# A change to a kernel

A Trainium2 kernel in Tile for eight cores. Each change is traced through the code before it is run; then its result is given, and at the end why.

## The inputs

From the reference program:

~~~python
kernel_name = 'mk_seq_postln_d1_jaxref_r8_f053d9'
~~~

The reference program's inputs, by name, type and shape, before any split over the cores:

~~~text
L0_attn_q: bfloat16 [4, 512, 128]
L0_attn_Wq: bfloat16 [128, 128]
L0_attn_Wk: bfloat16 [128, 128]
L0_attn_Wv: bfloat16 [128, 128]
L0_attn_Wo: bfloat16 [128, 128]
L0_attn_bo: bfloat16 [128]
L0_ffn_Wqkv: bfloat16 [6, 128, 3072]
L0_ffn_q_scale: bfloat16 [6, 64]
L0_ffn_k_scale: bfloat16 [6, 64]
L0_ffn_Wo: bfloat16 [6, 1024, 128]
L0_ffn_ln_g: bfloat16 [6, 128]
L0_ffn_ln_b: bfloat16 [6, 128]
L0_ffn_W1: bfloat16 [6, 128, 682]
L0_ffn_b1: bfloat16 [6, 682]
L0_ffn_W2: bfloat16 [6, 341, 128]
L0_ffn_b2: bfloat16 [6, 128]
~~~

## The kernel

This version passes the check below. Parts that the changes do not touch are left out, as marked.

~~~python
import math
import ml_dtypes
import numpy as np
from concourse import bass, mybir
AF = mybir.ActivationFunctionType
ALU = mybir.AluOpType
AX = mybir.AxisListType
F32 = mybir.dt.float32
BF16 = mybir.dt.bfloat16
BF = ml_dtypes.bfloat16
PSUM = bass.MemoryType.PSUM
NL = 6
DI = 341
def input_shard_spec():
    return {}
def _slopes():
    start = 2.0 ** (-(2.0 ** (-(math.log2(16) - 3))))
    return [start * start**i for i in range(16)]
def _rotary(n, centre):
    half = np.arange(0, 64, 2, dtype=np.float64)
    inv = 1.0 / 10000.0 ** (half / 64)
    t = np.arange(n, dtype=np.float64) - centre
    fr = np.concatenate([inv, inv])[:, None] * t[None, :]
    base = (half + 0.4 * 64) / (1.4 * 64)
    base = np.concatenate([base, base])
    sc = base[:, None] ** (t[None, :] / 16.0)
    return np.cos(fr), np.sin(fr), sc
# ... lines 28 to 45 left out
def slow_path(tc, ins, out):
# ... lines 47 to 49 left out
    with (
        tc.tile_pool(name="z_c", bufs=1) as cp,
        tc.tile_pool(name="z_w", bufs=1) as wp,
        tc.tile_pool(name="z_t", bufs=1) as sp,
        tc.tile_pool(name="z_p", bufs=1, space=PSUM) as pp,
    ):
        ldc = nc.sync.dma_start
        rot = cp.tile([64, 4, 512], F32, name="z_rot")
        ldc(out=rot[:], in_=cd["s_rot"][:, :, :])
        perm = cp.tile([64, 64], F32, name="z_perm")
        ldc(out=perm[:], in_=cd["s_perm"][:, :])
        rel = cp.tile([128, 4, 512], F32, name="z_rel")
        ldc(out=rel[:], in_=cd["s_rel"][:, :].rearrange("(a p) j -> p a j", p=128))
        msk = cp.tile([128, 4, 512], F32, name="z_msk")
        ldc(out=msk[:], in_=cd["s_msk"][:, :].rearrange("(a p) j -> p a j", p=128))
        idf = cp.tile([128, 128], F32, name="z_idf")
        ldc(out=idf[:], in_=cd["s_id"][:, :])
        idb = cp.tile([128, 128], BF16, name="z_idb")
        nc.vector.tensor_copy(idb[:], idf[:])
        avg = cp.tile([128, 128], F32, name="z_avg")
        nc.vector.memset(avg[:], 1.0 / 128)
        ones = cp.tile([64, 64], F32, name="z_one")
        nc.vector.memset(ones[:], 1.0)
        eps = cp.tile([128, 1], F32, name="z_eps")
        nc.vector.memset(eps[:], 1e-5)
        lnb = cp.tile([128, 1], F32, name="z_lnb")
        nc.vector.memset(lnb[:], 0.5 * 20 * math.log(2.0))
        x = cp.tile([128, 512], F32, name="z_x")
        x1 = cp.tile([128, 512], F32, name="z_x1")
        xb = cp.tile([128, 512], BF16, name="z_xb")
        xs = cp.tile([128, 512], F32, name="z_xs")
        att = cp.tile([128, 4, 1024], BF16, name="z_att")
        att_t = cp.tile([128, 8, 512], BF16, name="z_attT")
        v = cp.tile([128, 4, 1024], BF16, name="z_v")
        def psum(i, shape=(128, 512), dt=F32):
            return pp.tile(list(shape), dt, name="z_ps%d" % i)
        def layer_norm(src, dst, g=None, b=None):
            mu = psum(0)
            nc.tensor.matmul(mu[:], avg[:], src[:], start=True, stop=True)
            d = sp.tile([128, 512], F32, name="z_d")
            nc.vector.tensor_tensor(d[:], src[:], mu[:], op=ALU.subtract)
            sq = sp.tile([128, 512], F32, name="z_sq")
# ... lines 92 to 94 left out
            r = sp.tile([128, 512], F32, name="z_r")
# ... lines 96 to 102 left out
        def attention(qt, kt, h, dh, tab, coef):
            for a in range(4):
                s_ps = psum(2)
                nc.tensor.matmul(s_ps[:], qt[:, a * 128 : (a + 1) * 128], kt[:], start=True, stop=True)
                s = sp.tile([128, 512], F32, name="z_s")
                nc.vector.scalar_tensor_tensor(s[:], tab[:, a, :], coef, s_ps[:], op0=ALU.mult, op1=ALU.add)
                m = sp.tile([128, 1], F32, name="z_m")
                nc.vector.reduce_max(m[:], s[:], axis=AX.X, negate=True)
                p = sp.tile([128, 512], BF16, name="z_pr")
                l = sp.tile([128, 1], F32, name="z_l")
                nc.scalar.activation(p[:], s[:], AF.Exp, bias=m[:], accum_out=l[:])
                pt_ps = psum(3, (128, 4, 128), BF16)
                for c in range(4):
                    nc.tensor.transpose(pt_ps[:, c, :], p[:, c * 128 : (c + 1) * 128], idb[:])
                pt = sp.tile([128, 4, 128], BF16, name="z_pt")
                nc.vector.tensor_copy(pt[:], pt_ps[:])
                o = psum(4, (128, 64))
                for c in range(4):
                    nc.tensor.matmul(
                        o[:, :dh], pt[:, c, :], v[:, c, h * dh : (h + 1) * dh], start=c == 0, stop=c == 3
                    )
                rl = sp.tile([128, 1], F32, name="z_rl")
                nc.vector.reciprocal(rl, l[:])
                nc.vector.tensor_scalar(att[:, a, h * dh : (h + 1) * dh], o[:, :dh], rl, None, op0=ALU.mult)
        def project_out(w, nch):
            for c in range(nch):
                for a in range(4):
                    t = psum(5, (128, 128), BF16)
                    nc.tensor.transpose(t[:], att[:, a, c * 128 : (c + 1) * 128], idb[:])
                    nc.vector.tensor_copy(att_t[:, c, a * 128 : (a + 1) * 128], t[:])
            y = psum(6)
            for c in range(nch):
                nc.tensor.matmul(y[:], w[:, c, :], att_t[:, c, :], start=c == 0, stop=c == nch - 1)
            return y
        def shifted(src, dst):
            nc.vector.tensor_copy(dst[0:64, :], src[0:64, :])
            nc.vector.tensor_copy(dst[64:128, 1:512], src[64:128, 0:511])
            nc.vector.memset(dst[64:128, 0:1], 0.0)
        with tc.For_i(0, 4, 1) as b:
            xin = wp.tile([128, 4, 128], BF16, name="z_xin")
# ... lines 143 to 152 left out
            for n in ("Wq", "Wk", "Wv", "Wo"):
                wl = wp.tile([128, 1, 128], BF16, name="z_l0" + n)
# ... lines 155 to 157 left out
                wt = wp.tile([128, 1, 128], BF16, name="z_l0t" + n)
                nc.vector.tensor_copy(wt[:, 0, :], t[:])
                w4.append(wt)
            bo = wp.tile([128, 1], BF16, name="z_bo")
            nc.sync.dma_start(out=bo[:], in_=ins["L0_attn_bo"][:].rearrange("(p o) -> p o", o=1))
            bof = wp.tile([128, 1], F32, name="z_bof")
# ... lines 164 to 168 left out
            for h in range(16):
                qk = []
                for n in range(2):
                    ps = psum(n)
                    nc.tensor.matmul(ps[:8, :], w4[n][:, 0, h * 8 : h * 8 + 8], xb[:], start=True, stop=True)
                    t = sp.tile([8, 512], BF16, name="z_q%d" % n)
# ... lines 175 to 181 left out
            with tc.For_i(0, NL, 1) as i:
                lw = lambda n: ins["L0_ffn_" + n]
                wqkv = wp.tile([128, 3072], BF16, name="z_wqkv")
                nc.sync.dma_start(out=wqkv[:], in_=lw("Wqkv")[bass.ds(i, 1), :, :].rearrange("o p c -> p (o c)"))
                wo = wp.tile([128, 8, 128], BF16, name="z_wo")
# ... lines 187 to 189 left out
                w1 = wp.tile([128, 2 * DI], BF16, name="z_w1")
                nc.sync.dma_start(out=w1[:], in_=lw("W1")[bass.ds(i, 1), :, :].rearrange("o p c -> p (o c)"))
                w2 = wp.tile([128, 3, 128], BF16, name="z_w2")
# ... lines 193 to 197 left out
                vb = wp.tile([128, 16], BF16, name="z_vb")
                nc.vector.memset(vb[:], 0.0)
                def col(k, name, o, n):
                    nc.sync.dma_start(
                        out=vb[:n, k : k + 1], in_=lw(name)[bass.ds(i, 1), o : o + n].rearrange("o p -> p o")
                    )
# ... lines 204 to 211 left out
                vf = wp.tile([128, 16], F32, name="z_vf")
# ... lines 213 to 225 left out
                for h in range(16):
                    qk = []
                    for n in range(2):
# ... lines 229 to 231 left out
                        qr = sp.tile([64, 512], F32, name="z_qr")
                        nc.scalar.activation(qr[:], ps[:64, :], AF.Copy)
                        sq = sp.tile([64, 512], F32, name="z_q2")
# ... lines 235 to 237 left out
                        r = sp.tile([64, 512], F32, name="z_qn")
# ... lines 239 to 246 left out
                        t1 = sp.tile([64, 512], F32, name="z_t1")
                        nc.vector.tensor_tensor(t1[:], pr[:64, :], rot[:, 2 * n + 1, :], op=ALU.mult)
                        nc.vector.tensor_tensor(qr[:], qr[:], rot[:, 2 * n, :], op=ALU.mult)
                        t = sp.tile([64, 512], F32, name="z_qq%d" % n)
# ... lines 251 to 262 left out
                for c, (o, n) in enumerate(cs):
                    g_ps = psum(0)
                    nc.tensor.matmul(g_ps[:n, :], w1[:, DI + o : DI + o + n], xb[:], start=True, stop=True)
                    g = sp.tile([128, 512], F32, name="z_g")
# ... lines 267 to 269 left out
                    hm = sp.tile([128, 512], BF16, name="z_h%d" % c)
# ... lines 271 to 280 left out
            res = sp.tile([128, 4, 128], BF16, name="z_res")
# ... lines 282 to 288 left out
def _slope8(h):
    return 2.0 ** (-0.5 * (h - 2))
def _hi_lo(v):
    hi = np.asarray(v, np.float64).astype(BF).astype(np.float64)
    return hi, (np.asarray(v, np.float64) - hi).astype(BF).astype(np.float64)
def fast_consts():
# ... lines 295 to 297 left out
    avg = np.full((128, 128), 1.0 / 128)
    diag = np.concatenate([np.eye(128) * 2.0 ** (1 - m) for m in range(9)], 1)
    t1 = -2.0 * np.maximum(i[:, None] - i[None, :], 0)
    t2 = -2.0 * np.maximum(i[None, :] - i[:, None], 0)
    tt = []
    for t in (t1, t2):
        hi, lo = _hi_lo(t * math.sqrt(2.0))
        tt += [t, hi, lo]
    qtab = np.zeros((128, 4, 256))
    ktab = np.zeros((2, 128, 4, 512))
    pos = np.arange(256)
    for h in range(16):
        hg, g = divmod(h, 4)
        hi, lo = _hi_lo(_slope8(h))
        r = 32 * g + 8
        for n, v in enumerate((pos, pos, hi, lo, hi, lo)):
            qtab[r + n, hg, :] = v
        for half in range(2):
            sg = 1.0 if half == 0 else -1.0
            al = np.concatenate([np.full(128, -1.0), np.full(128, 1.0), np.full(256, sg)])
            be = -al * np.concatenate([pos, pos])
            ga = np.concatenate([np.zeros(256), np.full(256, -256.0)])
            for n, v in enumerate((al * hi, al * lo, be, be, ga, ga)):
                ktab[half, r + n, hg, :] = v
    blk = np.zeros((128, 8, 32))
    selr = np.zeros((128, 8, 128))
    oneh = np.zeros((128, 8, 32))
    oneh[:, 0, 8:] = 1.0
    for j in range(8):
        oneh[:, j, j] = 1.0
    for n in range(2):
        for pp in range(4):
            for par in range(2):
                r = 8 * n + 2 * pp + par
                blk[64 * par : 64 * par + 64, 4 * n + pp, r] = 1.0
                for g in range(2):
                    selr[32 * g + r, 4 * n + pp, 64 * par : 64 * par + 64] = 1.0
    perm = np.zeros((128, 128))
    for par in range(2):
        for d in range(32):
            perm[64 * par + d + 32, 64 * par + d] = -1.0
            perm[64 * par + d, 64 * par + d + 32] = 1.0
    c, s, sc = _rotary(290, 145)
    rot = np.stack([np.concatenate([a, a], 0) for a in (c * sc, s * sc, c / sc, s / sc)], 1)
    msk = np.zeros((2, 128, 2, NQ))
    j = np.arange(128)[:, None]
    q = np.arange(NQ)[None, :]
    bad = (j < q) | (j > q + 32)
    msk[:, :, :, :] = np.where(bad, -1e30, 0.0)[None, :, None, :]
    msk[0, :, 0, :] = np.where(bad | ((j < 34) & (q >= 2)), -1e30, 0.0)
    lnb = np.zeros((128, 1))
    for r in range(128):
        lnb[r] = (13 if r % 32 < 8 else 10) * math.log(2.0)
    flat = lambda a: np.asarray(a).reshape(128, -1)
    early = np.concatenate([flat(a) for a in (iden, cm, avg, qtab, diag, np.stack(tt, 1))], 1).astype(BF)
    late = np.concatenate([flat(a) for a in (perm, blk, selr, oneh, rot)], 1).astype(BF)
    half = np.concatenate([ktab.reshape(2, 128, -1), msk.reshape(2, 128, -1)], 2).astype(BF)
    flag = np.stack([np.zeros((128, 1)), np.ones((128, 1))]).astype(np.float32)
    return early, late, half, flag, lnb.astype(np.float32)
NQ, NK = 87, 119
STAGES, SKEW = 10, 1
OWN = (2, 1, 2)
WIN = (0, 86, 171)
KCH = ((0, 86), (86, 171), (171, 290))
CH = ((0, 128), (128, 128), (256, 85))
SET_LN_EXP = "natural_log_exp_and_others"
def kernel(tc, ins, outs):
    nc = tc.nc
    out = outs[0]
    with tc.tile_pool(name="keep", bufs=1) as keep:
        flag = fast_path(tc, ins, out, keep)
        bad = nc.values_load(flag[0:1, 0:1], min_val=0, max_val=1 << 20)
    with tc.If(bad > 0):
        slow_path(tc, ins, out)
def fast_path(tc, ins, out, keep):
    nc = tc.nc
    V, A, P, T = nc.vector, nc.scalar, nc.gpsimd, nc.tensor
# ... lines 375 to 380 left out
    flag = keep.tile([1, 1], mybir.dt.int32, name="badflag")
    with (
        tc.tile_pool(name="c", bufs=1) as cp,
        tc.tile_pool(name="w", bufs=3) as wp,
        tc.tile_pool(name="t", bufs=2) as sp,
        tc.tile_pool(name="s", bufs=3) as st,
        tc.tile_pool(name="m", bufs=2) as mt,
        tc.tile_pool(name="psw", bufs=3, space=PSUM) as pw,
        tc.tile_pool(name="psn", bufs=2, space=PSUM) as pn,
    ):
        pid = nc.sync.partition_id()
        half = pid % 2
        bat = pid // 2
        pid_v = nc.vector.partition_id()
        slot = (pid_v // 2) * 2
        xt = cp.tile([128, 4, 128], BF16, name="xt")
        q_in = ins["L0_attn_q"]
        nc.sync.dma_start(
            out=xt[:, 0:2, :], in_=q_in[bass.ds(bat, 1), bass.ds(half * 256, 256), :].rearrange("o (a p) c -> p (o a) c", p=128)
        )
        nc.sync.dma_start(
            out=xt[:, 2:4, :], in_=q_in[bass.ds(bat, 1), bass.ds(256 - half * 256, 256), :].rearrange("o (a p) c -> p (o a) c", p=128)
        )
        wst = cp.tile([128, 4, 128], BF16, name="wst")
        for n, k in enumerate(("Wq", "Wk", "Wv", "Wo")):
            nc.scalar.dma_start(out=wst[:, n, :], in_=ins["L0_attn_" + k][:, :])
        early = cp.tile([128, early_np.shape[1]], BF16, name="early")
        nc.scalar.dma_start(out=early[:, 0:384], in_=early_d[:, 0:384])
        nc.scalar.dma_start(out=early[:, 384:], in_=early_d[:, 384:])
        hc = cp.tile([128, half_np.shape[2]], BF16, name="hc")
        nc.sync.dma_start(out=hc[:], in_=half_d[bass.ds(half, 1), :, :].rearrange("o p c -> p (o c)"))
        fl = cp.tile([128, 1], F32, name="fl")
        nc.sync.dma_start(out=fl[:], in_=flag_d[bass.ds(half, 1), :, :].rearrange("o p c -> p (o c)"))
        late = cp.tile([128, late_np.shape[1]], BF16, name="late")
        nc.sync.dma_start(out=late[:], in_=late_d[:, :])
        vst = cp.tile([31, 128], BF16, name="vst")
        f = lambda n: ins["L0_ffn_" + n]
        nc.sync.dma_start(out=vst[0:6, :], in_=f("ln_g")[:, :])
        nc.sync.dma_start(out=vst[6:12, :], in_=f("ln_b")[:, :])
        nc.sync.dma_start(out=vst[12:18, :], in_=f("b2")[:, :])
        for d in range(2):
            nc.sync.dma_start(out=vst[18:24, 64 * d : 64 * d + 64], in_=f("q_scale")[:, :])
            nc.sync.dma_start(out=vst[24:30, 64 * d : 64 * d + 64], in_=f("k_scale")[:, :])
        nc.sync.dma_start(out=vst[30:31, :], in_=ins["L0_attn_bo"][:].rearrange("(o c) -> o c", o=1))
        lnb = cp.tile([128, 1], F32, name="lnb")
        nc.sync.dma_start(out=lnb[:], in_=lnb_d[:, :])
        brow = cp.tile([1, NL, 2, 384], BF16, name="brow")
        P.memset(brow[:], 0.0)
        nc.sync.dma_start(
            out=brow[:, :, :, 0:DI], in_=f("b1")[:, :].rearrange("(o l) (s c) -> o l s c", o=1, s=2)
        )
        wqkv, wo, w1, w2 = [], [], [], []
        for l in range(NL):
            a = wp.tile([128, 3072], BF16, name="wqkv")
            nc.sync.dma_start(out=a[:], in_=f("Wqkv")[l])
            b = wp.tile([128, 8, 128], BF16, name="wo")
            nc.sync.dma_start(out=b[:], in_=f("Wo")[l].rearrange("(a p) c -> p a c", p=128))
            c = wp.tile([128, 2, 384], BF16, name="w1")
            P.memset(c[:, :, DI:384], 0.0)
            nc.sync.dma_start(out=c[:, :, 0:DI], in_=f("W1")[l].rearrange("p (s c) -> p s c", s=2))
            d = wp.tile([128, 3, 128], BF16, name="w2")
            nc.sync.dma_start(out=d[:, 0:2, :], in_=f("W2")[l, 0:256, :].rearrange("(a p) c -> p a c", p=128))
            nc.sync.dma_start(out=d[0:85, 2, :], in_=f("W2")[l, 256:341, :])
            wqkv.append(a)
            wo.append(b)
            w1.append(c)
            w2.append(d)
        e = 0
        def take(t, n, shape=None):
            nonlocal e
            v = t[:, e : e + n]
            e += n
            return v if shape is None else v.rearrange("p (a b) -> p a b", a=shape)
        iden, cm, avg = take(early, 128), take(early, 128), take(early, 128)
        qtab = take(early, 1024, 4)
        diag = take(early, 9 * 128, 9)
        ttab = take(early, 6 * 128, 6)
        e = 0
        perm = take(late, 128)
        blk = take(late, 256, 8)
        selr = take(late, 1024, 8)
        oneh = take(late, 256, 8)
        rot = take(late, 4 * 290, 4)
        e = 0
        ktab = take(hc, 2048, 4)
        mask = take(hc, 2 * NQ, 2)
        eps = cp.tile([128, 1], F32, name="eps")
        V.memset(eps[:], 1e-5)
        shift0 = cp.tile([128, 1], F32, name="shift0")
        V.memset(shift0[:], -20.0)
        back = cp.tile([128, 1], F32, name="back")
        V.memset(back[:], -28 * math.log(2.0))
        ones = cp.tile([1, 128], BF16, name="ones")
        V.memset(ones[:], 1.0)
        smax = cp.tile([128, NQ], F32, name="smax")
        P.memset(smax[:], 0.0)
        smin = cp.tile([128, NQ], F32, name="smin")
        P.memset(smin[:], 0.0)
        bad = cp.tile([128, 4], F32, name="bad")
        every = [cp.tile([128, 8, 34], BF16, name="every%d" % l) for l in range(NL)]
        gath = cp.tile([128, 8, 258], BF16, name="gath")
        def wide(name="wide"):
            return pw.tile([128, 2, 512], F32, name="wide")
        def narrow():
            return pn.tile([128, 512], F32, name="narrow")
        last_act = [None]
        def ln_exp_table():
            ins_ = A.preload_act_table_set(SET_LN_EXP)
            return ins_
        def copy(eng, o, i):
            if eng is A:
                A.activation(o, i, AF.Copy)
            else:
                eng.tensor_copy(o, i)
        def track(src):
            P.tensor_tensor(smax[0:64, :], smax[0:64, :], src, op=ALU.add)
            low = st.tile([64, NQ], F32, name="low")
            P.tensor_scalar(low[:], src, 2.0**-34, None, op0=ALU.is_lt)
            P.tensor_tensor(smin[0:64, :], smin[0:64, :], low[:], op=ALU.add)
        def plain_ln(src, dst):
            xb_ = sp.tile([128, 256], BF16, name="ln_xb")
# ... lines 502 to 504 left out
            d = sp.tile([128, 256], F32, name="ln_d")
            V.tensor_tensor(d[:], src, mu[:, :256], op=ALU.subtract)
            sq = sp.tile([128, 256], BF16, name="ln_sq")
# ... lines 508 to 510 left out
            r = sp.tile([128, 256], F32, name="ln_r")
            A.activation(r[:], var[:, :256], AF.Ln, bias=eps[:])
            A.activation(r[:], r[:], AF.Exp, scale=-0.5)
            V.tensor_tensor(dst, d[:], r[:], op=ALU.mult)
        with tc.collective(
            replica_groups=[list(range(8))], shared_outs=[t[:] for t in every] + [gath[:]], sems=NL + 1
        ) as cc:
            ln_exp_table()
# ... lines 519 to 522 left out
            xb = cp.tile([128, 512], BF16, name="xb")
            V.tensor_copy(xb[:], tpb[:, 0:512])
            x0 = cp.tile([128, 256], F32, name="x0")
# ... lines 526 to 530 left out
            wpad = cp.tile([128, 2, 4, 4, 32], BF16, name="wpad")
# ... lines 532 to 537 left out
            wvo = cp.tile([128, 2, 128], BF16, name="wvo")
# ... lines 539 to 542 left out
            vec = cp.tile([128, 31], F32, name="vec")
            A.activation(vec[:], tvb[:, 0:31], AF.Copy)
            def wp_of(n, hg):
                return wpad[:, n, hg, :, :].rearrange("p g d -> p (g d)")
            q0 = cp.tile([128, 4, 256], BF16, name="q0")
# ... lines 548 to 554 left out
            k0 = cp.tile([128, 4, 512], BF16, name="k0")
# ... lines 556 to 560 left out
            v0 = cp.tile([128, 4, 16, 9], BF16, name="v0")
# ... lines 562 to 568 left out
            o0 = pn.tile([128, 2, 16, 16], F32, name="narrow")
            isq = 8**-0.5
            for hg in range(4):
                for gp in range(2):
                    p0 = sp.tile([128, 2, 4, 256], BF16, name="p0")
# ... lines 574 to 607 left out
                    for s in range(2):
                        h = 4 * hg + 2 * gp + s
                        for qt in range(2):
                            for kt in range(4):
                                T.matmul(
# ... lines 613 to 616 left out
                                    stop=kt == 3,
                                    skip_group_check=True,
                                )
            sum0 = sp.tile([128, 2, 16], F32, name="sum0")
# ... lines 621 to 625 left out
            rec0 = sp.tile([128, 2, 16], F32, name="rec0")
            V.reciprocal(rec0[:], sum0[:])
            a0 = sp.tile([128, 2, 16, 8], BF16, name="a0")
# ... lines 629 to 635 left out
            at = sp.tile([128, 256], BF16, name="at")
# ... lines 637 to 639 left out
            xp = sp.tile([128, 256], F32, name="xp")
            V.scalar_tensor_tensor(xp[:], y0[:, :256], vec[:, 30:31], x0[:], op0=ALU.add, op1=ALU.add)
            x1 = cp.tile([128, 256], F32, name="x1")
            plain_ln(xp[:], x1[:])
            def layer_tiles():
                xs = [st.tile([128, NK], BF16, name="xs%d" % s) for s in range(3)]
                X = [st.tile([128, NQ], F32, name="X%d" % s) for s in range(3)]
                P.memset(xs[0][64:128, 0:1], 0.0)
                return xs, X
            def halo(l, xs0, X0):
                cc.wait_inc(cc.sems[l], 16, acquire=[every[l][:]])
                hal = st.tile([128, 34], F32, name="hal")
                V.tensor_scalar(
                    hal[:], every[l][:, bass.ds(slot, 1), :].rearrange("p o f -> p (o f)"), fl[:], None, op0=ALU.mult
                )
                V.tensor_copy(xs0[0:64, 0:34], hal[0:64, :])
                V.tensor_copy(xs0[64:128, 1:35], hal[64:128, :])
                P.tensor_copy(X0[:, 0:2], hal[:, 32:34])
            def send(l, snd):
                cc.remote_dma_broadcast_einops(every[l][:], snd, remote_sem=cc.sems[l], repeat="R p f -> S p R f")
            snd = st.tile([128, 34], BF16, name="snd")
            V.tensor_copy(snd[:], x1[:, 222:256])
            send(0, snd[:])
            xs, X = layer_tiles()
            V.tensor_copy(xs[0][0:64, 34:119], x1[0:64, 0:85])
            V.tensor_copy(xs[0][64:128, 35:119], x1[64:128, 0:84])
            V.tensor_copy(xs[1][0:64, :], x1[0:64, 52:171])
            V.tensor_copy(xs[1][64:128, :], x1[64:128, 51:170])
            V.tensor_copy(xs[2][0:64, :], x1[0:64, 137:256])
            V.tensor_copy(xs[2][64:128, :], x1[64:128, 136:255])
            P.tensor_copy(X[0][:, 2:87], x1[:, 0:85])
            P.tensor_copy(X[1][:], x1[:, 84:171])
            P.tensor_copy(X[2][:], x1[:, 169:256])
            halo(0, xs[0], X[0])
            dds = []
            for l in range(NL):
                d = cp.tile([128, 2, 2, 128], BF16, name="dd%d" % l)
                for n in range(2):
                    c = 18 + 6 * n + l
                    P.tensor_scalar(d[:, n, 0, :], iden, vec[:, c : c + 1], None, op0=ALU.mult)
                    P.tensor_scalar(d[:, n, 1, :], perm, vec[:, c : c + 1], None, op0=ALU.mult)
                dds.append(d)
            def cols(name, n):
                size = {"raw0": 8 * NQ, "sq0": 8 * NQ, "u0": 16 * NQ, "rsb0": 8 * NQ}.get(name, 16 * NK if name == "u1" else 8 * NK)
                return mt.tile([128, size], BF16, name=name)[:, :n]
            def qk_stage(l, s, xw, kf, res):
                dd = dds[l]
                c0, c1 = KCH[s]
# ... lines 688 to 690 left out
                )
                order = (1, 0) if s == 2 else (0, 1)
                big = max(NQ, c1 - c0)
                us, sqs = {}, {}
                for k, n in enumerate(order):
                    _, x0_, nt, rc0 = span[n]
                    w = wide()
                    for p in range(8):
                        b, pp = divmod(p, 4)
                        T.matmul(
                            w[:, b, pp * nt : pp * nt + nt],
                            wqkv[l][:, n * 1024 + p * 128 : n * 1024 + p * 128 + 128],
                            xw[:, x0_ : x0_ + nt],
                            start=True,
                            stop=True,
# ... lines 706 to 710 left out
                    if n == 0:
                        P.tensor_tensor(sq, raw, raw, op=ALU.mult)
                    else:
                        V.tensor_tensor(sq, raw, raw, op=ALU.mult)
                    for t in range(2):
                        V.tensor_tensor(
                            u[:, t, :, :],
                            raw,
                            rot[:, 2 * n + t, rc0 : rc0 + nt].unsqueeze(1).broadcast_to([128, 8, nt]),
                            op=ALU.mult,
                        )
                    sqs[n] = sq
                    us[n] = u
                    yield
                ss = narrow()
                for k, n in enumerate(order):
                    nt = span[n][2]
                    for p in range(8):
                        g, pp = divmod(p, 4)
                        T.matmul(
                            ss[32 * g : 32 * g + 32, :nt],
                            blk[:, 4 * n + pp, :],
                            sqs[n][:, p, :],
                            start=k == 0 and pp == 0,
                            stop=True,
                            skip_group_check=True,
                        )
                rl = st.tile([64, NK], F32, name="rl")[:, :big]
                V.tensor_scalar(rl, ss[0:64, :big], 1e-24, None, op0=ALU.max)
                A.activation(rl, rl, AF.Ln, scale=2.0**20)
                rb = st.tile([64, NK], BF16, name="rb")[:, :big]
                A.activation(rb, rl, AF.Exp, scale=-0.5, bias=lnb[0:64, :])
                res["vt"] = v_stage(l, s, xw)
                yield
                for n in order:
                    _, x0_, nt, rc0 = span[n]
                    w = wide()
                    for pp in range(4):
                        for g in range(2):
                            T.matmul(
                                w[:, g, pp * nt : pp * nt + nt],
                                selr[32 * g : 32 * g + 32, 4 * n + pp, :],
                                rb[32 * g : 32 * g + 32, :nt],
                                start=True,
# ... lines 755 to 758 left out
                    A.activation(rsb, w[:, :, : 4 * nt], AF.Copy)
                    w = wide()
                    for t in range(2):
                        for b in range(2):
                            T.matmul(
                                w[:, b, : 4 * nt],
                                dd[:, n, t, :],
                                us[n][:, t, 4 * b : 4 * b + 4, :].rearrange("p a t -> p (a t)"),
                                start=t == 0,
                                stop=t == 1,
                            )
                    if n == 0:
                        qf = res["qf"] = st.tile([128, 8, nt], BF16, name="qf")
                        dst = qf[:].rearrange("p (b a) t -> p b a t", b=2)
                    else:
                        dst = kf[:, :, c0:c1].rearrange("p (b a) t -> p b a t", b=2)
                    V.tensor_tensor(
                        dst,
# ... lines 777 to 779 left out
                    )
                    yield
            def v_stage(l, s, xw):
                vt = mt.tile([128, 1024], BF16, name="vt")
                w = wide()
                for b in range(2):
                    T.matmul(
                        w[0:NK, b, :], xw[:], wqkv[l][:, 2048 + b * 512 : 2560 + b * 512], start=True, stop=True
                    )
                V.tensor_copy(vt[0:NK, :].rearrange("p (b c) -> p b c", b=2), w[0:NK, :, :])
                return vt
            def attention(l, s, kf, res):
                qf, vt = res["qf"], res["vt"]
                pt = mt.tile([128, 2, 2, 4, NQ], BF16, name="pt")
                mk = mask[:, 0 if s == 0 else 1, :].unsqueeze(1).broadcast_to([128, 4, NQ])
                sm = narrow()
                for ph in range(2):
                    w = wide()
                    for par in range(2):
                        T.matmul(
                            w[0:NK, par, : 4 * NQ].rearrange("p (a q) -> p a q", a=4),
                            iden[:, 0:NK],
                            mk,
                            start=True,
                            stop=True,
                            skip_group_check=True,
                        )
                    for pp in range(4):
                        for par in range(2):
                            r = 64 * par
                            T.matmul(
                                w[0:NK, par, pp * NQ : pp * NQ + NQ],
                                kf[r : r + 64, 4 * ph + pp, WIN[s] : WIN[s] + NK],
                                qf[r : r + 64, 4 * ph + pp, :],
                                start=False,
                                stop=True,
                                skip_group_check=True,
                                tile_position=(r, 0),
                            )
                    A.activation(
                        pt[0:NK, ph, :, :, :].rearrange("p a b q -> p a (b q)"), w[0:NK, :, : 4 * NQ], AF.Exp
                    )
                    for pp in range(4):
                        for par in range(2):
                            j = 2 * pp + par
                            T.matmul(
                                sm[32 * ph : 32 * ph + 32, :NQ],
                                oneh[0:NK, j, :],
                                pt[0:NK, ph, par, pp, :],
                                start=j == 0,
                                stop=True,
                                skip_group_check=True,
                            )
                    yield
                smf = st.tile([64, NQ], F32, name="smf")
                V.tensor_copy(smf[:], sm[0:64, :NQ])
                track(smf[:])
                lr = st.tile([64, NQ], F32, name="lr")
                A.activation(lr[:], smf[:], AF.Ln, scale=2.0**-28)
                rb = st.tile([64, NQ], BF16, name="rbo")
                A.activation(rb[:], lr[:], AF.Exp, scale=-1.0, bias=back[0:64, :])
                o = wide()
                for p in range(8):
                    ph, pp = divmod(p, 4)
                    for par in range(2):
                        r = 64 * par
                        T.matmul(
                            o[r : r + 64, ph, pp * NQ : pp * NQ + NQ],
                            vt[0:NK, p * 128 + r : p * 128 + r + 64],
                            pt[0:NK, ph, par, pp, :],
                            start=True,
                            stop=True,
                            skip_group_check=True,
                        )
                ob = mt.tile([128, 2, 4 * NQ], BF16, name="ob")
                A.activation(ob[:], o[:, :, : 4 * NQ], AF.Copy)
                yield
                w = wide()
                for pp in range(4):
                    for g in range(2):
                        T.matmul(
                            w[:, g, pp * NQ : pp * NQ + NQ],
                            selr[32 * g : 32 * g + 32, pp, :],
                            rb[32 * g : 32 * g + 32, :],
                            start=True,
                            stop=True,
                            tile_position=(32 * g, 0),
                        )
                on = mt.tile([128, 2, 4 * NQ], BF16, name="on")
                V.tensor_tensor(on[:], ob[:], w[:, :, : 4 * NQ], op=ALU.mult)
                y = narrow()
                for p in range(8):
                    b, pp = divmod(p, 4)
                    T.matmul(
                        y[:, :NQ], wo[l][:, p, :], on[:, b, pp * NQ : pp * NQ + NQ], start=p == 0, stop=p == 7
                    )
                res["y"] = y
            def feed_forward(l, s, res, Xs, nxs, nX):
                y = res["y"]
                o = OWN[s]
                m = NQ - o
                ys = st.tile([128, 86], BF16, name="ys")[:, : m]
                V.tensor_tensor(ys[0:64, :], y[0:64, o:NQ], Xs[0:64, o:NQ], op=ALU.add)
                V.tensor_tensor(ys[64:128, :], y[64:128, o - 1 : NQ - 1], Xs[64:128, o - 1 : NQ - 1], op=ALU.add)
                Y = st.tile([128, 86], F32, name="Y")[:, : m]
                V.tensor_tensor(Y[:], y[:, o:NQ], Xs[:, o:NQ], op=ALU.add)
                yield
                dps = narrow()
                T.matmul(dps[:, :m], cm, ys[:], start=True, stop=True)
                sq = st.tile([128, 86], BF16, name="fsq")[:, : m]
                A.activation(sq[:], dps[:, :m], AF.Square)
                var = narrow()
                T.matmul(var[:, :m], avg, sq[:], start=True, stop=True)
                r = st.tile([128, 86], F32, name="fr")[:, : m]
                A.activation(r[:], var[:, :m], AF.Ln, bias=eps[:])
                A.activation(r[:], r[:], AF.Exp, scale=-0.5)
                xn = st.tile([128, 86], BF16, name="xn")[:, : m]
                V.tensor_tensor(xn[:], dps[:, :m], r[:], op=ALU.mult)
                xg = st.tile([128, 86], BF16, name="xg")[:, : m]
                V.tensor_scalar(xg[:], xn[:], vec[:, l : l + 1], vec[:, 6 + l : 7 + l], op0=ALU.mult, op1=ALU.add)
                yield
                w = wide()
                for h in (1, 0):
                    for c in range(3):
                        T.matmul(
                            w[:, h, c * m : c * m + m],
                            brow[:, l, h, c * 128 : c * 128 + 128],
                            ones[:, :m],
                            start=True,
                            stop=False,
                        )
                        T.matmul(
                            w[:, h, c * m : c * m + m], w1[l][:, h, c * 128 : c * 128 + 128], xg[:], start=False, stop=True
                        )
                gl = st.tile([128, 3 * 86], BF16, name="gl")[:, : 3 * m]
                last = A.activation(gl[:], w[:, 1, : 3 * m], AF.Gelu)
                if s == 0:
                    with tc.issue_after(last.ins):
                        ln_exp_table()
                hs = st.tile([128, 3 * 86], BF16, name="hs")[:, : 3 * m]
                V.tensor_tensor(hs[:], w[:, 0, : 3 * m], gl[:], op=ALU.mult)
                yield
                y2 = narrow()
                for c, (_, n) in enumerate(CH):
                    T.matmul(
                        y2[:, :m], w2[l][:n, c, :], hs[:n, c * m : c * m + m], start=c == 0, stop=c == 2
                    )
                b2 = vec[:, 12 + l : 13 + l]
                def emit(dst, lo, hi, i0, i1):
                    V.scalar_tensor_tensor(
                        dst, y2[lo:hi, i0 - o : i1 - o], b2[lo:hi, :], Y[lo:hi, i0 - o : i1 - o], op0=ALU.add, op1=ALU.add
                    )
                if l < NL - 1 and s == 2:
                    snd = st.tile([128, 34], BF16, name="snd")
                    emit(snd[:], 0, 128, 53, 87)
                    send(l + 1, snd[:])
                Xn = nX[s]
                emit(Xn[:, o:NQ], 0, 128, o, NQ)
                if l == NL - 1:
                    return
                V.tensor_copy(nxs[s][0:64, 32 + o : NK], Xn[0:64, o:NQ])
                V.tensor_copy(nxs[s][64:128, 33 + o : NK], Xn[64:128, o : NQ - 1])
                if s == 0:
                    P.tensor_copy(nxs[1][0:64, 0:33], Xn[0:64, 54:87])
                    P.tensor_copy(nxs[1][64:128, 0:34], Xn[64:128, 53:87])
                    P.tensor_copy(nX[1][:, 0:1], Xn[:, 86:87])
                if s == 1:
                    P.tensor_copy(nxs[2][0:64, 0:34], Xn[0:64, 53:87])
                    P.tensor_copy(nxs[2][64:128, 0:35], Xn[64:128, 52:87])
                    P.tensor_copy(nX[2][:, 0:2], Xn[:, 85:87])
                if s == 2:
                    halo(l + 1, nxs[0], nX[0])
            def stream(l, s, xw, Xs, kf, nxs, nX):
                res = {}
                yield from qk_stage(l, s, xw, kf, res)
                yield from attention(l, s, kf, res)
                yield from feed_forward(l, s, res, Xs, nxs, nX)
            tail = []
            for l in range(NL):
                nxs, nX = layer_tiles()
                kf = mt.tile([128, 8, 290], BF16, name="kf")
                run = [stream(l, s, xs[s], X[s], kf, nxs, nX) for s in (2, 1, 0)]
                for t in range(STAGES + 2 * SKEW):
                    for i, r in enumerate(run):
                        if 0 <= t - SKEW * i < STAGES:
                            next(r)
                    if tail:
                        for r in tail:
                            next(r, None)
                        tail = []
                for r in run:
                    next(r)
                next(run[0], None)
                next(run[1], None)
                tail = [run[2]]
                xs, X = nxs, nX
            for r in tail:
                next(r, None)
            xf = sp.tile([128, 256], F32, name="xf")
            V.tensor_tensor(xf[:, 0:85], X[0][:, 2:87], x1[:, 0:85], op=ALU.add)
            V.tensor_tensor(xf[:, 85:171], X[1][:, 1:87], x1[:, 85:171], op=ALU.add)
            V.tensor_tensor(xf[:, 171:256], X[2][:, 2:87], x1[:, 171:256], op=ALU.add)
            fin = sp.tile([128, 256], BF16, name="finb")
            plain_ln(xf[:], fin[:])
            mine = sp.tile([128, 258], BF16, name="mine")
            lim = sp.tile([128, 2], F32, name="lim")
# ... lines 986 to 994 left out
            V.tensor_copy(mine[:, 0:256], tfb[:, 0:256])
            cc.remote_dma_broadcast_einops(gath[:], mine[:], remote_sem=cc.sems[NL], repeat="R p f -> S p R f")
            cc.wait_inc(cc.sems[NL], 16, acquire=[gath[:]])
        ov = out[:, :, :].rearrange("b (h p t) c -> p (b h) (t c)", h=2, p=128)
        nc.sync.dma_start(out=ov[:, 0:4, :], in_=gath[:, 0:4, 0:256])
        nc.scalar.dma_start(out=ov[:, 4:8, :], in_=gath[:, 4:8, 0:256])
        fb = sp.tile([128, 1], F32, name="fb")
        V.tensor_reduce(fb[:], gath[:, :, 256:258], axis=AX.XY, op=ALU.add)
        fbb = sp.tile([128, 1], BF16, name="fbb")
        V.tensor_copy(fbb[:], fb[:])
        fp = narrow()
        T.matmul(fp[0:1, 0:1], fbb[:], oneh[:, 0, 0:1], start=True, stop=True)
        V.tensor_copy(flag[:], fp[0:1, 0:1])
    return flag
~~~

## The check

Each version is built for the chip and then run in the instruction-level simulator with its race detector on. The run must end, and the outputs must be finite and agree with the reference within bounds. A version can fail by a data race, a semaphore race, a deadlock, NaN or inf, wrong values, a read of memory that it has not written, or a refusal by the build. The simulator fills memory that was never written with NaN and refuses most reads of bytes that still belong to an earlier tile. Tile gives a tile its slot at its first write; tiles of one tag take their slots in the order in which the code first writes them, while other ready work may be reordered; a deadlock over slots is found when the kernel is built.

## Change 1, to the kernel above

~~~diff
--- before.py
+++ after.py
@@ -355,7 +355,9 @@
     flag = np.stack([np.zeros((128, 1)), np.ones((128, 1))]).astype(np.float32)
     return early, late, half, flag, lnb.astype(np.float32)
 NQ, NK = 87, 119
-STAGES, SKEW = 10, 1
+STAGES, SKEW = 12, 1
+ET = mybir.EngineType
+MANUAL = {ET.PE, ET.Activation, ET.DVE}
 OWN = (2, 1, 2)
 WIN = (0, 86, 171)
 KCH = ((0, 86), (86, 171), (171, 290))
@@ -670,7 +672,6 @@
             P.tensor_copy(X[0][:, 2:87], x1[:, 0:85])
             P.tensor_copy(X[1][:], x1[:, 84:171])
             P.tensor_copy(X[2][:], x1[:, 169:256])
-            halo(0, xs[0], X[0])
             dds = []
             for l in range(NL):
                 d = cp.tile([128, 2, 2, 128], BF16, name="dd%d" % l)
@@ -722,6 +723,7 @@
                     sqs[n] = sq
                     us[n] = u
                     yield
+                res["vt"] = v_stage(l, s, xw)
                 ss = narrow()
                 for k, n in enumerate(order):
                     nt = span[n][2]
@@ -740,7 +742,6 @@
                 A.activation(rl, rl, AF.Ln, scale=2.0**20)
                 rb = st.tile([64, NK], BF16, name="rb")[:, :big]
                 A.activation(rb, rl, AF.Exp, scale=-0.5, bias=lnb[0:64, :])
-                res["vt"] = v_stage(l, s, xw)
                 yield
                 for n in order:
                     _, x0_, nt, rc0 = span[n]
@@ -793,6 +794,18 @@
                 pt = mt.tile([128, 2, 2, 4, NQ], BF16, name="pt")
                 mk = mask[:, 0 if s == 0 else 1, :].unsqueeze(1).broadcast_to([128, 4, NQ])
                 sm = narrow()
+                def sums(ph):
+                    for pp in range(4):
+                        for par in range(2):
+                            j = 2 * pp + par
+                            T.matmul(
+                                sm[32 * ph : 32 * ph + 32, :NQ],
+                                oneh[0:NK, j, :],
+                                pt[0:NK, ph, par, pp, :],
+                                start=j == 0,
+                                stop=True,
+                                skip_group_check=True,
+                            )
                 for ph in range(2):
                     w = wide()
                     for par in range(2):
@@ -819,18 +832,8 @@
                     A.activation(
                         pt[0:NK, ph, :, :, :].rearrange("p a b q -> p a (b q)"), w[0:NK, :, : 4 * NQ], AF.Exp
                     )
-                    for pp in range(4):
-                        for par in range(2):
-                            j = 2 * pp + par
-                            T.matmul(
-                                sm[32 * ph : 32 * ph + 32, :NQ],
-                                oneh[0:NK, j, :],
-                                pt[0:NK, ph, par, pp, :],
-                                start=j == 0,
-                                stop=True,
-                                skip_group_check=True,
-                            )
                     yield
+                    sums(ph)
                 smf = st.tile([64, NQ], F32, name="smf")
                 V.tensor_copy(smf[:], sm[0:64, :NQ])
                 track(smf[:])
@@ -867,6 +870,7 @@
                         )
                 on = mt.tile([128, 2, 4 * NQ], BF16, name="on")
                 V.tensor_tensor(on[:], ob[:], w[:, :, : 4 * NQ], op=ALU.mult)
+                yield
                 y = narrow()
                 for p in range(8):
                     b, pp = divmod(p, 4)
@@ -888,6 +892,7 @@
                 T.matmul(dps[:, :m], cm, ys[:], start=True, stop=True)
                 sq = st.tile([128, 86], BF16, name="fsq")[:, : m]
                 A.activation(sq[:], dps[:, :m], AF.Square)
+                yield
                 var = narrow()
                 T.matmul(var[:, :m], avg, sq[:], start=True, stop=True)
                 r = st.tile([128, 86], F32, name="fr")[:, : m]
@@ -947,34 +952,34 @@
                     P.tensor_copy(nxs[2][0:64, 0:34], Xn[0:64, 53:87])
                     P.tensor_copy(nxs[2][64:128, 0:35], Xn[64:128, 52:87])
                     P.tensor_copy(nX[2][:, 0:2], Xn[:, 85:87])
-                if s == 2:
-                    halo(l + 1, nxs[0], nX[0])
             def stream(l, s, xw, Xs, kf, nxs, nX):
                 res = {}
                 yield from qk_stage(l, s, xw, kf, res)
                 yield from attention(l, s, kf, res)
                 yield from feed_forward(l, s, res, Xs, nxs, nX)
             tail = []
-            for l in range(NL):
-                nxs, nX = layer_tiles()
-                kf = mt.tile([128, 8, 290], BF16, name="kf")
-                run = [stream(l, s, xs[s], X[s], kf, nxs, nX) for s in (2, 1, 0)]
-                for t in range(STAGES + 2 * SKEW):
-                    for i, r in enumerate(run):
-                        if 0 <= t - SKEW * i < STAGES:
-                            next(r)
-                    if tail:
+            with tc.manual_schedule(engines=MANUAL):
+                for l in range(NL):
+                    nxs, nX = layer_tiles()
+                    kf = mt.tile([128, 8, 290], BF16, name="kf")
+                    run = [stream(l, s, xs[s], X[s], kf, nxs, nX) for s in (2, 1, 0)]
+                    for t in range(STAGES + 2 * SKEW):
+                        if t == 2 * SKEW:
+                            halo(l, xs[0], X[0])
+                        for i, r in enumerate(run):
+                            if 0 <= t - SKEW * i < STAGES:
+                                next(r)
                         for r in tail:
                             next(r, None)
                         tail = []
-                for r in run:
-                    next(r)
-                next(run[0], None)
-                next(run[1], None)
-                tail = [run[2]]
-                xs, X = nxs, nX
-            for r in tail:
-                next(r, None)
+                    for r in run:
+                        next(r)
+                    next(run[0], None)
+                    next(run[1], None)
+                    tail = [run[2]]
+                    xs, X = nxs, nX
+                for r in tail:
+                    next(r, None)
             xf = sp.tile([128, 256], F32, name="xf")
             V.tensor_tensor(xf[:, 0:85], X[0][:, 2:87], x1[:, 0:85], op=ALU.add)
             V.tensor_tensor(xf[:, 85:171], X[1][:, 1:87], x1[:, 85:171], op=ALU.add)
~~~

### Trace

1. The hunks, in order.
   - `STAGES` goes from 10 to 12; `ET` and `MANUAL = {PE, Activation, DVE}` are added.
   - `halo(0, ...)` is removed before the `dds` loop.
   - `res["vt"] = v_stage(...)` moves from after `rb` to before `ss`. It touches tags `vt` (pool `m`, `bufs=2`) and `wide` (`bufs=3`, 2 banks each).
   - `sums(ph)` takes the sum matmuls after the yield. It touches `sm` (tag `narrow`, `bufs=2`) and `pt`.
   - A yield is added after `on`, and another after the `Square` of `dps`.
   - `halo(l + 1, ...)` is removed from `feed_forward`; `halo(l, xs[0], X[0])` now runs at `t == 2 * SKEW`.
   - The layer loop is put under `tc.manual_schedule(engines=MANUAL)`.

2. Does the yield count still fit the driver? `qk_stage` has 2 + 1 + 2 = 5, `attention` 2 + 1 + 1 = 4, and `feed_forward` 1 + 1 + 1 + 1 = 4, together 13. Twelve `next` calls in the loop, one in `for r in run: next(r)` and a 14th that finishes make 14. The old count was 11 with 10 + 1 + 1. No `StopIteration` arises, so the count agrees.

3. The stages are numbered for the later steps. S1 and S2 are raw, square and rotary. S3 is `vt`, `ss`, `rl`, `rb`. S4 and S5 are norm and `qf`/`kf`. S6 is scores of `ph` 0. S7 is `sums(0)` and scores of `ph` 1. S8 is `sums(1)`, `smf`, `o`, `ob`. S9 is `on`; S10 `y`, `ys`, `Y`; S11 `dps`; S12 `var`, `xn`, `xg`; S13 `gl`, `hs`; S14 `y2`. At trip t, run[0] (s=2) does S(t+1), run[1] (s=1) S(t), run[2] (s=0) S(t-1), in that order.

4. Does the moved halo write before its readers? `halo(l, xs[0], X[0])` comes at t=2, directly before run[2] does S1 on `xs[0]`. The previous layer's tail runs at t=0 and writes columns 32 + 2 = 34 and up of rows 0:64 and 35 and up of rows 64:128; the halo writes 0:34 and 1:35, and column 0 is the memset. For l=0 those columns come from `x1`. `X[0][:, 0:2]` is read only at S10. All bytes are covered.

5. Can the halo's wait go unmet? `send(l + 1, ...)` is in S14 of s=2, run by `next(run[0], None)` before the next layer begins, and `send(0, ...)` precedes the block. Every core emits its send before its wait for the same `cc.sems[l]`, each semaphore has its own index, and the target stays 16. No cross-core cycle appears.

6. `narrow` has 2 slots. `sm` now lives S7 to S8, `dps` S11 to S12, and `var` is written while `dps` lives. At t=7 run[0] finishes `sm` before run[1] opens its own. At t=8 run[1] finishes before run[2] opens. At t=9 run[0]'s `y` stands beside run[2]'s `sm`. At t=11 `dps` and `var` of run[0] are two, and run[1]'s `dps` comes after `xn` has read the first. At most two are live in program order, and slots come from a free pool, so two suffice.

7. Does `sums` respect the accumulation bits? `sm` rows 0:32 and 32:64 are different quadrants, and each group starts with `start=j == 0`. The Trainium skill's PSUM page clears bits per bank and quadrant, so `sums(1)` leaves the first group alone. `smf` reads after both.

8. The `m` tags have 2 slots. For `pt`: run[0] t=5 to 7, run[1] t=6 to 8, run[2] opens at t=7 after run[0]'s S8. Two suffice. For `on`: run[0] t=8 to 9, run[1] t=9 to 10, run[2] opens at t=10 after run[1]'s S10. Two suffice.

9. Is `vt` as lucky? It is written by `V.tensor_copy(vt[0:NK, :]...)` in S3 and last read in S8 by `vt[0:NK, p * 128 + r : ...]`. Run[0] holds one from t=2 to t=7, run[1] one from t=3 to t=8, and run[2] first writes a third at t=4. Three are live against `tc.tile_pool(name="m", bufs=2)`. The old code had the same overlap, but there the vector engine could take later ready work while that copy waited. With `DVE`, `PE` and `Activation` in `MANUAL`, whose name and engine list mean the written order is kept on those engines, this freedom goes.

10. The consequence is followed through layer 0.
   - At t=4 run[2]'s `vt` copy on the vector engine needs run[0]'s `vt` freed, which needs run[0]'s `o` matmuls of t=7.
   - Those need run[0]'s `pt`, written by the `Exp` at t=5 and t=6 on the scalar engine.
   - Ahead of them on that engine stands run[2]'s `A.activation(rl, rl, AF.Ln, ...)` of t=4.
   - It reads `rl`, written by `V.tensor_scalar(rl, ...)`, which follows the `vt` copy on the vector engine.

   This closes a cycle: vector copy, tensor `o`, scalar `Exp`, scalar `Ln`, vector `rl`, vector copy. No other instruction frees a `vt` slot earlier; run[1]'s is held until t=8.

11. Is there an earlier one? `us[n] = u` lives from S1 or S2 until the `dd` matmuls. With `order` (1, 0) for s=2 and (0, 1) otherwise, the `n=0` tile is held by run[0] from t=1 to t=4, by run[1] from t=1 to t=4, and written by run[2] at t=2. The allocation is in left-out lines of `qk_stage`, yet `cols` sizes a name `u0` and draws from the same two-slot pool. It points to the same stall at t=2, but the verdict does not need it.

12. Most three-slot tags of pool `s` are brief. `rb` is freed by run[0]'s S5 at t=4 before run[2] writes; `Y`, `xg` and `hs` reach exactly three, with run[2]'s released in the tail. `wide` tiles in the printed stages start and end within one stage. None of these fails.

13. Weighing: the halo move, the counts and the PSUM slots hold. The three live `vt` tiles on two slots, under fixed order on three engines, form a cycle on every schedule that keeps that order, and the build meets it before any run. The remaining doubt is whether the manual schedule lets slot waits be overtaken. A deadlock is forecast.

Verdict before the run: it deadlocks (chance of passing: 6 in 100).

### Result

The version deadlocked.

~~~text
concourse.bass_interp.DeadlockException: Deadlock detected!
Tile w1_188 (needed by I-189, InstMemset from kernel.py::441) is waiting for a slot of tag 'w1' (without tag= or offset=, a tile's tag is its name) of pool 'w' (bufs=3); all of that tag's slots are held by w1_158, w1_168, w1_178.
Tile xs0_2054 (needed by I-2060, InstMemset from kernel.py::649) is waiting for a slot of tag 'xs0' (without tag= or offset=, a tile's tag is its name) of pool 's' (bufs=3); all of that tag's slots are held by xs0_1349, xs0_606, xs0_654.
Tile wqkv_184 (needed by I-185, InstDMACopy from kernel.py::437) is waiting for a slot of tag 'wqkv' (without tag= or offset=, a tile's tag is its name) of pool 'w' (bufs=3); all of that tag's slots are held by wqkv_154, wqkv_164, wqkv_174.
Tile wo_186 (needed by I-187, InstDMACopy from kernel.py::439) is waiting for a slot of tag 'wo' (without tag= or offset=, a tile's tag is its name) of pool 'w' (bufs=3); all of that tag's slots are held by wo_156, wo_166, wo_176.
Tile w2_191 (needed by I-192, InstDMACopy from kernel.py::444) is waiting for a slot of tag 'w2' (without tag= or offset=, a tile's tag is its name) of pool 'w' (bufs=3); all of that tag's slots are held by w2_161, w2_171, w2_181.
Tile u0_771 (needed by I-773, InstTensorTensor from kernel.py::717) is waiting for a slot of tag 'u0' (without tag= or offset=, a tile's tag is its name) of pool 'm' (bufs=2); all of that tag's slots are held by u0_690, u0_706.
Tile wide_835 (needed by I-836, InstMatmult from kernel.py::751) is waiting for a slot of tag 'wide' (without tag= or offset=, a tile's tag is its name) of pool 'psw' (bufs=3); all of that tag's slots are held by wide_786, wide_793, wide_819.
If the tiles on a line above must be live at the same time, raise bufs= for their tag or give some of them another tag.
Core 0, ins I-190, InstDMACopy from kernel.py::442 deadlocked waiting for instruction I-189, InstMemset from kernel.py::441 to complete in instruction I-190
[cut]
~~~

## Trying a fix

Step 11 found it: `u0_771`, written at line 717, waits at t=2 while `u0_690` and `u0_706` hold both slots of pool `m`. Step 9 gives the same slip for `vt`, reached later. Both need three slots, which pool `s` already gives.

~~~diff
--- before.py
+++ after.py
@@ -683,5 +683,5 @@
             def cols(name, n):
                 size = {"raw0": 8 * NQ, "sq0": 8 * NQ, "u0": 16 * NQ, "rsb0": 8 * NQ}.get(name, 16 * NK if name == "u1" else 8 * NK)
-                return mt.tile([128, size], BF16, name=name)[:, :n]
+                return (st if name == "u0" else mt).tile([128, size], BF16, name=name)[:, :n]
             def qk_stage(l, s, xw, kf, res):
                 dd = dds[l]
@@ -782,5 +782,5 @@
                     yield
             def v_stage(l, s, xw):
-                vt = mt.tile([128, 1024], BF16, name="vt")
+                vt = st.tile([128, 1024], BF16, name="vt")
                 w = wide()
                 for b in range(2):
~~~

With three slots each, no stream's `u0` or `vt` waits for a reader written later, and both tags are empty before the next layer writes them. The other printed tags then fit in written order: `u1` frees run[0]'s tile at t=3 before run[2] writes. The added space is 2784 + 2048 bytes per partition, which likely fits. A tile in left-out lines, or an ordering fault that the deadlock hid, is the remaining risk. Chance of passing: 85 in 100.

The patched version passed the check.

The run confirms that a third slot each for `u0` and `vt` ends the deadlock with all three engines still in written order; the patched version was not run on a chip. No overlap and no part of the change is given up, only space. That `cols` allocates `u0`, and when `u1` is freed, rest on left-out lines. Neither hunk was run alone, so the need for the `vt` slot rests on the trace. The printed lines show no further place to mend.

## Why change 1 failed

On an engine kept in written order, a write that waits for a slot holds all later work there, so the release it needs must not depend on that later work, directly or through another engine's queue. Slot counts come from `bufs`, and the order from `MANUAL`. Before the change, vector and tensor work that was ready could pass such a waiting write, so three overlapping streams could share two slots.

On a chip. The build stops while the instructions are being ordered, so no program exists and nothing reaches a chip.

The trace in hindsight. Steps 9, 10 and 11 decided it. The `vt` cycle of step 10 recounts as sound, but it needs t=4, while `u0` stops the vector queue at t=2. Step 11 had the reported tag and trip, resting on left-out allocation lines, and held that the verdict did not need it.

Step 12 holds for `wide`: the patched version leaves that tag at three slots and passes, so its wait in the message was a consequence of the stopped vector queue. That wait also closes the `u0` cycle: line 751 is the `selr` matmul, and on the tensor queue it stands ahead of the `dd` matmuls that would free a `u0` slot. Step 12 errs on `xg`: its last reader is the `w1` matmul of S13, so run[2]'s tile is released before the tail; the count of three stands.

Step 4 misplaces the halo: `halo(l, xs[0], X[0])` opens trip t=2, ahead of S3 of s=2 and S2 of s=1, not directly before S1 of s=0. It still precedes its readers, so its conclusion stands. Step 13 says that the build meets the `vt` cycle; it met the `u0` one first. The message settles the doubt of step 13: the slot wait was not overtaken.

To carry over. When a manual schedule fixes the order on several engines, count each tag's live tiles trip by trip, and for every count above `bufs` check whether the releasing instruction stands behind a queue that waits, PSUM tags included.
